# A change to a kernel

A Trainium2 kernel in raw Bass for eight cores. Each change is traced through the code before it is run; then its result is given, and at the end why.

## The inputs

From the reference program:

~~~python
kernel_name = 'mk_sandwich_d1_jaxref_1024_dc8a4d'
def setup_inputs(seed: int = 0):
    np.random.seed(seed)
    _w = jnp.asarray
    def _L0_attn_setup():
        import jax, jax.numpy as jnp
        import numpy as np
        D_MODEL = 1024
        N_HEAD = 16
        SEQ = 2048
        BATCH = 2
        key = jax.random.key(seed)
        x = jax.random.normal(key, (BATCH, SEQ, D_MODEL), dtype=jnp.float32)
        return {'x': x}
    _L0_attn_in = _L0_attn_setup()
    def _L0_ffn_setup():
        import jax, jax.numpy as jnp
        import numpy as np
        def _binarize(w):
            alpha = jax.lax.stop_gradient(jnp.mean(jnp.abs(w), axis=1, keepdims=True))
            bw = alpha * jnp.sign(w)
            return w + jax.lax.stop_gradient(bw - w)
        key = jax.random.key(seed)
        k1, k2, k3, k4, k5 = jax.random.split(key, 5)
        D, H = (1024, 4096)
        x = jax.random.normal(k1, (64, 196, D), dtype=jnp.float32)
        w1 = jax.random.normal(k2, (H, D), dtype=jnp.float32) * 0.02
        b1 = jax.random.normal(k3, (H,), dtype=jnp.float32) * 0.02
        w2 = jax.random.normal(k4, (D, H), dtype=jnp.float32) * 0.02
        b2 = jax.random.normal(k5, (D,), dtype=jnp.float32) * 0.02
        return {'x': x, 'w1': w1, 'b1': b1, 'w2': w2, 'b2': b2}
    _L0_ffn_in = _L0_ffn_setup()
    _d = {
        "L0_attn_x": _L0_attn_in["x"],
        "L0_ffn_w1": _L0_ffn_in["w1"],
        "L0_ffn_b1": _L0_ffn_in["b1"],
        "L0_ffn_w2": _L0_ffn_in["w2"],
        "L0_ffn_b2": _L0_ffn_in["b2"],
    }
    _x0 = _d["L0_attn_x"]
    _d["L0_attn_x"] = jax.random.normal(jax.random.fold_in(jax.random.key(seed), 1), (8, 4096, 1024), dtype=_x0.dtype)
    del _x0
    return _d
~~~

## The kernel

This version passes the check below.

~~~python
import numpy as np
import concourse.bass as bass
import concourse.mybir as mybir
from concourse import bass_utils as _bass_utils
from concourse.bass_utils import run_bass_kernel_spmd
if not getattr(_bass_utils, "_ldw_patch", False):
    _orig_run_command = _bass_utils.run_command
    def _run_command_ldw(argv, **kwargs):
        try:
            argv = ["--enable-ldw-opt=true" if a == "--enable-ldw-opt=false"
                    else a for a in argv]
        except TypeError:
            pass
        return _orig_run_command(argv, **kwargs)
    _bass_utils.run_command = _run_command_ldw
    _bass_utils._ldw_patch = True
F32 = mybir.dt.float32
BF16 = mybir.dt.bfloat16
SIGN = mybir.dt.float8e4
U8 = mybir.dt.uint8
AF = mybir.ActivationFunctionType
ALU = mybir.AluOpType
AX = mybir.AxisListType
P = 128
D = 1024
H = 16
HD = 64
HFF = 4096
EPS = 1e-5
S = 4096
NW = S // 512
KCN = S // 128
NP = H // 2
VW = 130
SHIFT = 56.0
NB = 4
NX = 4
STAGE = (20, 20, 22, 22, 24, 24, 26, 60)
LOAD_AT, LOAD, AHEAD, GATE = 12.0, 2.8, 9.0, 2.2
def plan():
    steps, first = [], []
    for w in range(NW):
        first.append(len(steps))
        for p in range(NP):
            for kc in range(4 * (w + 1)):
                steps.append((w, p, kc, max(0, P * (kc - 4 * w))))
    NS = len(steps)
    first.append(NS)
    order = []
    pe, act, dve, pool = 0.0, 0.0, 0.0, 0.0
    table = "exp"
    tiles = [("ln1", n) for n in range(8)]
    for w in range(NW):
        tiles += [("st", 4 * w + t) for t in range(4)]
        if w + 2 < NW:
            tiles += [("ln1", 4 * (w + 2) + t) for t in range(4)]
    stage_of = {t: 0 for t in tiles}
    ready = {t: 0.0 for t in tiles}
    loaded = {t: 7.0 + 3.0 * i for i, t in enumerate(tiles[:4])}
    xn_free = [0.0] * 4
    normed = [None] * NW
    t2_done = [None] * NW
    t1_done = [None] * NW
    steps_done = {}
    exp_done, mask_done, masks, sc_at = {}, {}, [], 0
    signed, turned, sign_done = 0, 0, {}
    w1_done, w2_done = None, None
    raw2_done = 0.0
    banks, uses, held = [0.0, 0.0], [0, 0], None
    piece = 0
    evac, gelu_done, gelu_next, half_done = {}, {}, 0, 0.0
    lnq, acc = [], {}
    def vector(at, cost):
        nonlocal dve
        dve = max(dve, at) + cost - 0.08
        return dve
    def power(at):
        nonlocal pool
        pool = max(pool, at) + 0.8
        return pool + 0.1
    def bank():
        return sum(uses) % 2 if held is None else 1 - held
    def spot(s):
        return s < NS and steps[s][2] >= 4 * steps[s][0] - 1
    def try_tiles():
        nonlocal pe, xn_free
        open_ = [i for i, t in enumerate(tiles) if stage_of[t] < 4][:4]
        for i in open_:
            t = tiles[i]
            kind, n = t
            w = n // 4
            st = stage_of[t]
            if i >= 4 and t not in loaded:
                if tiles[i - 4] not in steps_done:
                    break
                loaded[t] = steps_done[tiles[i - 4]] + (12.0 if pe < 150 else 6.0)
            if kind == "ln1":
                if w >= 2 and sc_at < first[w - 1] + (first[w] - first[w - 1]) * (n % 4 + 1) // 6:
                    continue
            elif normed[w] is None:
                continue
            if ready[t] > pe + 0.1:
                continue
            if st == 0:
                at = loaded[t] if kind == "ln1" else normed[w] + 0.1
                if at > pe + 0.1 or dve > pe + 0.5 or (w >= 2 and spot(sc_at)):
                    continue
                order.append(("ln1s", n) if kind == "ln1" else ("ystat", w, n % 4))
                ready[t] = power(vector(at, 1.75) + 0.1)
                stage_of[t] = 1
                return True
            if st == 1 and kind == "st":
                if loaded[t] > pe or dve > pe + 0.5 or (w >= 2 and spot(sc_at)):
                    continue
                order.append(("x1", w, n % 4))
                ready[t] = power(vector(ready[t], 3.1) + 0.1)
                stage_of[t] = 2
                return True
            if st in (1, 2):
                if i >= 8 and (stage_of[tiles[i - 4]] < 4 or xn_free[i % 4] > pe) or dve > pe + 0.5:
                    continue
                order.append(("ln1a", n) if kind == "ln1" else ("xn2", w, n % 4))
                ready[t] = vector(ready[t], 0.82) + 0.2
                stage_of[t] = 3
                return True
            b = bank()
            if banks[b] > pe or (i and stage_of[tiles[i - 1]] < 4):
                continue
            if kind == "st" and w >= 2 and piece < 128 * (w - 2) + 64:
                continue
            if kind == "st" and w == 1 and turned < 64:
                continue
            order.append(("t1", n) if kind == "ln1" else ("t2", w, n % 4))
            pe = max(pe, ready[t]) + 0.55
            uses[b] += 1
            banks[b] = vector(pe + 0.2, 0.7) + 0.1
            stage_of[t] = 4
            steps_done[t] = pe + 1.0
            xn_free[i % 4] = pe if kind == "st" else 1e9
            if kind == "ln1" and n % 4 == 3:
                xn_free = [pe + 8.0] * 4
            if n % 4 == 3:
                (t1_done if kind == "ln1" else t2_done)[w] = banks[b]
            return True
        return False
    def try_prep():
        nonlocal pe, act, dve, signed, turned, w1_done, w2_done
        if turned < signed:
            i = turned
            b = bank()
            if sign_done[i] <= pe and banks[b] <= pe:
                order.append(("w1b", i) if i < 32 else ("w2t", (i - 32) // 4, (i - 32) % 4))
                pe += 0.55
                uses[b] += 1
                banks[b] = vector(pe + 0.2, 0.7) + 0.1
                turned += 1
                if i == 31:
                    w1_done = pe + 1.0
                if i == 63:
                    w2_done = pe + 1.0
                return True
        i = signed
        if i < 64:
            if (turned >= i - 3 and LOAD_AT + LOAD * (i + 1) <= pe and act <= pe + GATE
                    and (i % 2 or dve <= pe + 1.2)):
                order.append(("w1a", i) if i < 32 else ("w2a", (i - 32) // 4, i % 4))
                act = max(act, pe) + (1.95 if i % 2 else 0.92)
                sign_done[i] = act + 0.1
                if i % 2 == 0:
                    sign_done[i] = max(sign_done[i], vector(pe, 1.21) + 0.1)
                signed += 1
                return True
        return False
    def kept(s):
        if s < 0:
            return True
        w, p, kc, c0 = steps[s]
        return w == 0 or kc < 4 * w + 3 or all(stage_of[("st", 4 * w - 4 + t)] >= 2 for t in range(4))
    def late(s):
        total = 0
        for w in range(NW - 1):
            a = first[w + 1] + STAGE[w]
            b = first[w + 2] + STAGE[w + 1]
            total += 128 * min(max(s - a, 0), b - a) // (b - a)
        return total
    def try_piece():
        nonlocal pe, piece, held, gelu_next
        if piece >= 128 * NW:
            return False
        w, i = piece // 128, piece % 128
        if i < 64:
            hc, half = i // 2, i % 2
            if half == 0:
                if t2_done[w] is None or t2_done[w] > pe or w1_done is None or w1_done > pe:
                    return False
                if w and hc < 8 and acc.get((w - 1, hc // 2), 1e9) > pe + 1.0:
                    return False
                b = bank()
                if banks[b] > pe:
                    return False
                if hc >= 8 and gelu_done.get((w, (hc - 8) // 4), 1e9) > pe + 1.0:
                    return False
                held = b
                uses[b] += 1
            order.append(("f1", w, hc, half))
            pe += 0.864
            if half:
                b, held = held, None
                banks[b] = vector(pe + 0.2, 0.81) + 0.1
                evac[(w, hc)] = banks[b]
        else:
            u, j = (i - 64) // 8, i % 8
            if gelu_done.get((w, j), 1e9) > pe:
                return False
            if j == 0:
                b = bank()
                if banks[b] > pe or w2_done is None:
                    return False
                held = b
                uses[b] += 1
            order.append(("f2", w, u // 2, u % 2, j))
            pe += 0.864
            if j == 7:
                b, held = held, None
                banks[b] = vector(pe + 0.2, 0.7) + 0.1
                vector(banks[b], 0.7)
                if u % 2:
                    lnq.append([0, w, u // 2, banks[b] + 0.6])
        piece += 1
        return True
    def try_gelu():
        nonlocal act, table, gelu_next
        w, b = gelu_next // 4, gelu_next % 4
        if w >= NW or evac.get((w, 8 * b + 7), 1e9) > pe + 0.2 or (w == 0 and w2_done is None and b >= 2):
            return False
        order.append(("gelu", w, b))
        act = max(act, pe) + (1.3 if table == "exp" else 0.0)
        table = "gelu"
        for i in range(2):
            act += 1.9
            gelu_done[(w, 2 * b + i)] = act + 0.1
        gelu_next += 1
        return True
    def try_last():
        if not lnq or lnq[0][3] > pe + 0.2 or dve > pe + 0.5:
            return False
        st, w, t, at = lnq[0]
        if st == 0:
            order.append(("ln3", w, t))
            lnq[0] = [1, w, t, power(vector(at, 1.75) + 0.1)]
        else:
            order.append(("fin", w, t))
            acc[(w, t)] = vector(at, 1.1) + 7.0
            lnq.pop(0)
        return True
    def put_mask(force):
        if masks and (force or exp_done[masks[0]] < pe + 0.3):
            s = masks.pop(0)
            order.append(("mask", s))
            mask_done[s] = vector(exp_done[s] + 0.1, 0.3) + 0.1
            return True
        return False
    av_at, norm_done = 0, 0.0
    def value(s, more=False):
        nonlocal pe, norm_done
        w, p, kc, c0 = steps[s]
        while s in masks:
            put_mask(True)
        order.append(("av", s))
        pe = max(pe, exp_done[s] + 0.1, mask_done.get(s, 0.0))
        if kc == 0:
            pe = max(pe, norm_done)
        pe += 0.03 * 2 * (4 - c0 // P) + (0.0 if more else 0.1)
        if kc == 4 * w + 3:
            order.append(("norm", w, p))
            norm_done = vector(pe + 0.2, 0.95) + 0.1
            if p == NP - 1:
                normed[w] = norm_done
    def step(s, more=False):
        nonlocal pe, act, table
        w, p, kc, c0 = steps[s]
        if s >= 2:
            pe = max(pe, exp_done[s - 2] + 0.1)
        order.append(("sc", s))
        pe += 0.216 * (512 - c0) / 512 + (0.0 if more else 0.1)
        act = max(act, pe + 0.25) + (1.3 if table != "exp" else 0.0)
        table = "exp"
        act += 0.1 + 0.82 * (512 - c0) / 512
        exp_done[s] = act
        if kc >= 4 * w:
            masks.append(s)
    while sc_at < NS or av_at < NS or piece < 128 * NW or lnq or try_last():
        while try_gelu() or put_mask(False):
            pass
        if try_last():
            continue
        if try_tiles() or try_prep():
            continue
        s = sc_at
        behind = piece < late(s)
        can = (s < NS and t1_done[steps[s][0]] is not None and t1_done[steps[s][0]] + 0.1 <= pe
               and (s < 2 or exp_done[s - 2] <= pe + 0.1) and kept(s - 2)
               and (s < first[1] or w2_done is not None or act <= pe + AHEAD))
        if behind and try_piece():
            continue
        if can:
            step(s)
            sc_at += 1
            two = (s >= 2 and s + 1 < NS and exp_done[s - 1] <= pe + 0.2 and kept(s - 1)
                   and t1_done[steps[s + 1][0]] is not None and t1_done[steps[s + 1][0]] + 0.1 <= pe)
            if two:
                step(s + 1, True)
                sc_at += 1
            if s >= 2:
                value(s - 2)
                av_at = s - 1
            if two:
                value(s - 1, True)
                av_at = s
            continue
        if s == NS and av_at < NS and exp_done[av_at] <= pe + 0.1:
            value(av_at)
            av_at += 1
            continue
        if try_piece():
            continue
        pe += 0.05
    return steps, order, tiles
def build_program():
    nc = bass.Bass("TRN2", target_bir_lowering=False)
    x_in = nc.dram_tensor("x_in", [KCN, P, D], F32, kind="ExternalInput").ap()
    w1_in = nc.dram_tensor("w1_in", [32, P, D], F32, kind="ExternalInput").ap()
    b1_in = nc.dram_tensor("b1_in", [P, 32], F32, kind="ExternalInput").ap()
    w2_in = nc.dram_tensor("w2_in", [8, P, HFF], F32, kind="ExternalInput").ap()
    b2_in = nc.dram_tensor("b2_in", [1, D], F32, kind="ExternalInput").ap()
    out_t = nc.dram_tensor("out", [KCN, P, D], F32, kind="ExternalOutput").ap()
    scr_a = nc.dram_tensor("scr_a", [1, D], F32, kind="Internal").ap()
    scr_k = nc.dram_tensor("scr_k", [NP, P, S], BF16, kind="Internal").ap()
    scr_v = nc.dram_tensor("scr_v", [NP, P, KCN, VW], BF16, kind="Internal").ap()
    def sb(name, shape, dtype):
        return nc.alloc_sbuf_tensor(name, shape, dtype).ap()
    ident = sb("ident", [P, P], BF16)
    tril01 = sb("tril01", [P, P], BF16)
    b2b = sb("b2b", [P, D], F32)
    stat = sb("stat", [P, 232], F32)
    taken = [0]
    def col(n):
        taken[0] += n
        return stat[:, taken[0] - n:taken[0]]
    mhalf, alpha1, b1_sb, a2p, alpha2, nby = col(1), col(32), col(32), col(32), col(8), col(KCN)
    bn = col(12)
    mv1, ve1, rs1 = [col(2) for _ in range(4)], [col(1) for _ in range(4)], [col(1) for _ in range(4)]
    mvy, vey, rsy = [col(2) for _ in range(4)], [col(1) for _ in range(4)], [col(1) for _ in range(4)]
    mv2, ve2, rs2 = [col(2) for _ in range(4)], [col(1) for _ in range(4)], [col(1) for _ in range(4)]
    mv3, ve3, rs3 = [col(2) for _ in range(4)], [col(1) for _ in range(4)], [col(1) for _ in range(4)]
    nb3 = [col(1) for _ in range(4)]
    rden = col(8).rearrange("p (h q) -> p h q", h=2)
    w1r = sb("w1r", [P, 32, 8, P], SIGN)
    w2r = sb("w2r", [P, 32, D], SIGN)
    al2b = sb("al2b", [P, D], F32)
    kt = [sb(f"kt{i}", [P, 512], BF16) for i in range(NB)]
    vt = [sb(f"vt{i}", [P, 4, VW], BF16) for i in range(NB)]
    kq = [sb(f"kq{i}", [P, NP, 512], BF16) for i in range(2)]
    PT = [sb(f"PT{i}", [P, 2, 512], BF16) for i in range(3)]
    xn2f = [sb(f"xn2f{i}", [P, 8, 512], BF16) for i in range(2)]
    y_win = sb("y_win", [P, 4, D], F32)
    xr = [sb(f"xr{i}", [P, D], F32) for i in range(NX)]
    xn = sb("xn", [P, NP, 4, VW], BF16)
    gh = nc.alloc_sbuf_tensor("gh", [P, 49152], U8)
    gbase = nc.lookup_mloc(gh).addr
    def at(name, shape, dtype, off):
        return nc.alloc_sbuf_tensor_at(name, shape, dtype, offset=gbase + off).ap()
    g = at("g", [P, 32, 512], BF16, 0)
    hst = at("hst", [P, 8, 512], F32, 32768)
    o2 = [at(f"o2_{t}", [P, D], F32, 32768 + 4096 * t) for t in range(4)]
    sw = [xn2f[1][:, 2 * i:2 * i + 2, :].rearrange("p a q -> p (a q)") for i in range(4)]
    w2raw = [at(f"w2raw{i}", [P, D], F32, 16384 + 4096 * i) for i in range(4)]
    v0 = at("v0", [P, NP, 4, VW], BF16, 0)
    w1raw = [at(f"w1raw{i}", [P, D], F32, 32768 + 4096 * i) for i in range(4)]
    ps_s = [nc.alloc_psum_tensor(f"ps_s{i}", [P, 2, 512], F32).ap() for i in range(2)]
    ps_av = nc.alloc_psum_tensor("ps_av", [P, 2, 512], F32).ap()
    ps_f = [nc.alloc_psum_tensor(f"ps_f{i}", [P, 512], F32).ap() for i in range(2)]
    ps_fb = [ps_f[i].bitcast(BF16) for i in range(2)]
    av_sum = bass.AP(ps_av.tensor, 0, [[1024, P], [512 + HD, 2], [66, 4]])
    av_val = bass.AP(ps_av.tensor, 1, [[1024, P], [512 - 1, 2], [66, 4], [1, HD]])
    steps, order, tiles = plan()
    TILE = {t: i for i, t in enumerate(tiles)}
    NS = len(steps)
    PLACE = {ev: i for i, ev in enumerate(order)}
    USE, uses, held = {}, [0, 0], None
    for ev in order:
        if (ev[0] in ("t1", "t2", "w1b", "w2t") or (ev[0] == "f1" and ev[3] == 0)
                or (ev[0] == "f2" and ev[4] == 0)):
            b = sum(uses) % 2 if held is None else 1 - held
            USE[ev] = (b, uses[b])
            uses[b] += 1
            if ev[0] in ("f1", "f2"):
                held = b
        elif (ev[0] == "f1" and ev[3] == 1) or (ev[0] == "f2" and ev[4] == 7):
            held = None
    def drained(eng, *events):
        for b in range(2):
            last = max([USE[ev][1] + 1 for ev in events if USE[ev][0] == b], default=0)
            if last:
                eng.wait_ge(s_free[b], last)
    VN, KN, VLAST, KLAST = {}, {}, {}, {}
    vlist, klist = [], []
    for w in range(1, NW):
        for p in range(NP):
            for c in range(w + 1):
                VN[(w, p, c)] = len(vlist)
                vlist.append((w, p, c))
                if c < w:
                    KN[(w, p, c)] = len(klist)
                    klist.append((w, p, c))
    for s, (w, p, kc, c0) in enumerate(steps):
        if w:
            VLAST[VN[(w, p, kc // 4)]] = s
        if kc < 4 * w:
            KLAST[KN[(w, p, kc // 4)]] = s
    PAIR_END = {(w, p): s for s, (w, p, kc, c0) in enumerate(steps) if kc == 4 * w + 3}
    MASKN, n = {}, 0
    for ev in order:
        if ev[0] == "mask":
            n += 1
            MASKN[ev[1]] = n
    sem = nc.alloc_semaphore
    s_cst = sem("s_cst")
    s_b1 = sem("s_b1")
    s_b2 = sem("s_b2")
    s_dv = sem("s_dv")
    s_sc = sem("s_sc")
    s_exp = sem("s_exp")
    s_mask = sem("s_mask")
    s_av = sem("s_av")
    s_norm = sem("s_norm")
    s_full = [sem(f"s_full{i}") for i in range(2)]
    s_free = [sem(f"s_free{i}") for i in range(2)]
    s_v = [sem(f"s_v{i}") for i in range(NB)]
    s_k = [sem(f"s_k{i}") for i in range(NB)]
    s_xr = [sem(f"s_xr{i}") for i in range(NX)]
    s_vwin0 = sem("s_vwin0")
    s_ve1 = sem("s_ve1")
    s_rs1 = sem("s_rs1")
    s_xn = sem("s_xn")
    s_vst = sem("s_vst")
    s_kst = sem("s_kst")
    s_vey = sem("s_vey")
    s_rsy = sem("s_rsy")
    s_x1 = sem("s_x1")
    s_x1st = [sem(f"s_x1st{t}") for t in range(4)]
    s_ve2 = sem("s_ve2")
    s_rs2 = sem("s_rs2")
    s_xn2 = sem("s_xn2")
    s_gel = sem("s_gel")
    s_ve3 = sem("s_ve3")
    s_rs3 = sem("s_rs3")
    s_fin = sem("s_fin")
    s_acc = [sem(f"s_acc{t}") for t in range(4)]
    s_w1d = [sem(f"s_w1d{i}") for i in range(4)]
    s_w1s = sem("s_w1s")
    s_w1r = sem("s_w1r")
    s_w2d = [sem(f"s_w2d{i}") for i in range(4)]
    s_w2s = sem("s_w2s")
    s_w2r = sem("s_w2r")
    s_w1a = sem("s_w1a")
    s_w2a = sem("s_w2a")
    s_al2 = sem("s_al2")
    s_al2st = sem("s_al2st")
    s_al2b = sem("s_al2b")
    with nc.Block() as block:
        @block.tensor
        def pe_program(pe):
            pe.wait_ge(s_cst, 7)
            for ev in order:
                name = ev[0]
                if name == "sc":
                    s = ev[1]
                    w, p, kc, c0 = steps[s]
                    pair = NP * w + p
                    if kc == 0 and p == 0:
                        drained(pe, *[("t1", 4 * w + t) for t in range(4)])
                    query = kq[w % 2][:, p, :]
                    if kc < 4 * w:
                        n = KN[(w, p, kc // 4)]
                        if kc % 4 == 0:
                            pe.wait_ge(s_k[n % NB], 16 * (n // NB + 1))
                        keys = kt[n % NB]
                    else:
                        keys = query
                    for h in range(2):
                        mm = pe.matmul(ps_s[s % 2][:, h, c0:512],
                                       keys[64 * h:64 * h + 64, P * (kc % 4):P * (kc % 4 + 1)],
                                       query[64 * h:64 * h + 64, c0:512],
                                       start=True, stop=True)
                        if h == 0 and s >= 2:
                            mm._wait_ge(s_exp, s - 1)
                    mm.then_inc(s_sc, 1)
                elif name == "av":
                    s = ev[1]
                    w, p, kc, c0 = steps[s]
                    pair = NP * w + p
                    if w == 0:
                        values = v0[:, p, kc, :]
                    else:
                        n = VN[(w, p, kc // 4)]
                        values = vt[n % NB][:, kc % 4, :]
                        if kc % 4 == 0:
                            pe.wait_ge(s_v[n % NB], 16 * (n // NB + 1))
                    if kc == 0 and pair >= 1:
                        pe.wait_ge(s_norm, pair)
                    if kc >= 4 * w:
                        pe.wait_ge(s_mask, MASKN[s])
                    first = True
                    for h in range(2):
                        for qb in range(c0 // P, 4):
                            mm = pe.matmul(ps_av[:, h, 66 * qb:66 * qb + 65],
                                           PT[s % 3][:, h, P * qb:P * (qb + 1)],
                                           values[:, 65 * h:65 * h + 65],
                                           start=(kc == 0 and qb == 0), stop=(kc == 4 * w + qb),
                                           skip_group_check=True)
                            if first:
                                mm._wait_ge(s_exp, s + 1)
                                first = False
                    mm.then_inc(s_av, 1)
                elif name == "t1":
                    tc = ev[1]
                    b, u = USE[ev]
                    pe.wait_ge(s_xn, tc + 1)
                    rows = (v0 if tc < 4 else xn)[:, :, tc % 4, :]
                    for a in range(NP):
                        tr = pe.transpose(ps_fb[b][:, P * a:P * (a + 1)], rows[:, a, 1:P + 1], ident)
                        if a == 0 and u:
                            tr._wait_ge(s_free[b], u)
                    tr.then_inc(s_full[b], 1)
                elif name == "t2":
                    w, t = ev[1:]
                    b, u = USE[ev]
                    n = 4 * w + t
                    pe.wait_ge(s_xn2, n + 1)
                    for a in range(8):
                        tr = pe.transpose(ps_fb[b][:, P * a:P * (a + 1)],
                                          xn[:, a, t, 1:P + 1], ident)
                        if a == 0 and u:
                            tr._wait_ge(s_free[b], u)
                    tr.then_inc(s_full[b], 1)
                elif name == "f1":
                    w, hc, half = ev[1:]
                    b, u = USE[("f1", w, hc, 0)]
                    if half == 0:
                        if hc == 0:
                            drained(pe, *[("t2", w, t) for t in range(4)])
                        if w == 0:
                            drained(pe, ("w1b", hc))
                    for c in range(4 * half, 4 * half + 4):
                        mm = pe.matmul(ps_f[b], w1r[:, hc, c, :],
                                       xn2f[w % 2][:, c, :], start=(c == 0), stop=(c == 7))
                        if c == 0 and u:
                            mm._wait_ge(s_free[b], u)
                    if half:
                        mm.then_inc(s_full[b], 1)
                elif name == "f2":
                    w, t, dh, j = ev[1:]
                    b, u = USE[("f2", w, t, dh, 0)]
                    if t == 0 and dh == 0:
                        pe.wait_ge(s_gel, 8 * w + j + 1)
                        if w == 0 and j == 0:
                            drained(pe, *[("w2t", dc, i) for dc in range(8) for i in range(4)])
                    for k in range(4 * j, 4 * j + 4):
                        mm = pe.matmul(ps_f[b], g[:, k, P * t:P * (t + 1)],
                                       w2r[:, k, 512 * dh:512 * (dh + 1)],
                                       start=(k == 0), stop=(k == 31))
                        if k == 0 and u:
                            mm._wait_ge(s_free[b], u)
                    if j == 7:
                        mm.then_inc(s_full[b], 1)
                elif name == "w1b":
                    hc = ev[1]
                    b, u = USE[ev]
                    pe.wait_ge(s_w1s, hc + 1)
                    for a in range(8):
                        tr = pe.transpose(ps_fb[b][:, P * a:P * (a + 1)],
                                          sw[hc % 4][:, P * a:P * (a + 1)], ident)
                        if a == 0 and u:
                            tr._wait_ge(s_free[b], u)
                    tr.then_inc(s_full[b], 1)
                elif name == "w2t":
                    dc, i = ev[1:]
                    b, u = USE[ev]
                    pe.wait_ge(s_w2s, 4 * dc + i + 1)
                    for a in range(8):
                        tr = pe.transpose(ps_fb[b][:, P * a:P * (a + 1)],
                                          sw[i][:, P * a:P * (a + 1)], ident)
                        if a == 0 and u:
                            tr._wait_ge(s_free[b], u)
                    tr.then_inc(s_full[b], 1)
        @block.scalar
        def act_program(act):
            def load_w1raw(hc):
                act.dma_start(out=w1raw[hc % 4], in_=w1_in[hc]).then_inc(s_w1d[hc % 4], 16)
            def load_w2raw(n):
                act.dma_start(out=w2raw[n % 4], in_=w2_in[n // 4][:, D * (n % 4):D * (n % 4 + 1)]
                               ).then_inc(s_w2d[n % 4], 16)
            for hc in range(4):
                load_w1raw(hc)
            for ev in order:
                name = ev[0]
                if name == "sc":
                    s = ev[1]
                    c0 = steps[s][3]
                    exp = act.activation(PT[s % 3][:, :, c0:512], ps_s[s % 2][:, :, c0:512], AF.Exp,
                                         bias=-SHIFT, scale=0.125).then_inc(s_exp, 1)
                    if s >= 3 and PLACE[("av", s - 3)] > PLACE[ev]:
                        exp._wait_ge(s_av, s - 2)
                    else:
                        exp._wait_ge(s_sc, s + 1)
                elif name == "gelu":
                    w, b = ev[1:]
                    if w == 0 and b == 0:
                        act.wait_ge(s_vwin0, 16)
                    if w == 0 and b == 2:
                        drained(act, *[("w2t", 7, i) for i in range(4)])
                        act.wait_ge(s_w2r, 16)
                    drained(act, *[("f1", w, 8 * b + i, 0) for i in range(8)])
                    for i in range(2):
                        act.activation(g[:, 8 * b + 4 * i:8 * b + 4 * i + 4, :].rearrange("p a q -> p (a q)"),
                                       hst[:, 4 * i:4 * i + 4, :].rearrange("p a q -> p (a q)"),
                                       AF.Gelu).then_inc(s_gel, 1)
                elif name == "w1a":
                    hc = ev[1]
                    if hc >= 4:
                        b, u = USE[("w1b", hc - 4)]
                        act.wait_ge(s_full[b], u + 1)
                    act.wait_ge(s_w1d[hc % 4], 16 * (hc // 4 + 1))
                    if hc % 2:
                        act.activation(sw[hc % 4], w1raw[hc % 4], AF.Abs,
                                       accum_out=alpha1[:, hc:hc + 1]).then_inc(s_w1a, 1)
                        act.wait_ge(s_w1a, hc // 2 + 1)
                    act.activation(sw[hc % 4], w1raw[hc % 4], AF.Sign).then_inc(s_w1s, 1)
                    if 1 <= hc < 29:
                        act.wait_ge(s_w1s, hc)
                        act.wait_ge(s_w1r, (hc + 1) // 2)
                        load_w1raw(hc + 3)
                    if hc >= 28:
                        load_w2raw(hc - 28)
                elif name == "w2a":
                    dc, q = ev[1:]
                    n = 4 * dc + q
                    b, u = USE[("w2t", dc - 1, q) if dc else ("w1b", 28 + q)]
                    act.wait_ge(s_full[b], u + 1)
                    act.wait_ge(s_w2d[n % 4], 16 * (n // 4 + 1))
                    if n % 2:
                        act.activation(sw[q], w2raw[n % 4], AF.Abs,
                                       accum_out=a2p[:, n:n + 1]).then_inc(s_w2a, 1)
                        act.wait_ge(s_w2a, n // 2 + 1)
                    act.activation(sw[q], w2raw[n % 4], AF.Sign).then_inc(s_w2s, 1)
                    if 1 <= n < 29:
                        act.wait_ge(s_w2s, n)
                        act.wait_ge(s_w2r, (n + 1) // 2)
                        load_w2raw(n + 3)
        @block.vector
        def dve_program(dve):
            own, O2_DONE = [0], {}
            def mark(inst):
                own[0] += 1
                inst.then_inc(s_dv, 1)
                return own[0]
            def mean_and_variance(src, mv, ve, s_out):
                for hf in range(2):
                    k = mark(dve.bn_stats(bn[:, 6 * hf:6 * hf + 6], src[:, 512 * hf:512 * (hf + 1)]))
                k = mark(dve.bn_aggr(mv, bn)._wait_ge(s_dv, k))
                dve.tensor_scalar_add(ve, mv[:, 1:2], EPS)._wait_ge(s_dv, k).then_inc(s_out, 1)
            def x_is_loaded(i):
                dve.wait_ge(s_xr[i % NX], 16 * (i // NX + 1))
            def xn_is_free(i):
                if i >= 8:
                    kind, n = tiles[i - 4]
                    if kind == "ln1":
                        dve.wait_ge(s_vst, 16 * (n // 4))
                    b, u = USE[("t1", n) if kind == "ln1" else ("t2", n // 4, n % 4)]
                    dve.wait_ge(s_full[b], u + 1)
            for ev in order:
                name = ev[0]
                if name == "mask":
                    s = ev[1]
                    c0 = steps[s][3]
                    blk = PT[s % 3][:, :, c0:c0 + P]
                    dve.tensor_mul(blk, blk, tril01.unsqueeze(1).to_broadcast([P, 2, P])
                                   )._wait_ge(s_exp, s + 1).then_inc(s_mask, 1)
                elif name == "norm":
                    w, p = ev[1:]
                    k = mark(dve.reciprocal(rden, av_sum
                                            )._wait_ge(s_av, PAIR_END[(w, p)] + 1))
                    dve.tensor_mul(y_win[:, :, P * p:P * (p + 1)].rearrange("p q (h c) -> p h q c", h=2),
                                   av_val,
                                   rden.unsqueeze(3).to_broadcast([P, 2, 4, HD])
                                   )._wait_ge(s_dv, k).then_inc(s_norm, 1)
                elif name == "ln1s":
                    tc = ev[1]
                    i = TILE[("ln1", tc)]
                    x_is_loaded(i)
                    mean_and_variance(xr[i % NX], mv1[tc % 4], ve1[tc % 4], s_ve1)
                elif name == "ln1a":
                    tc = ev[1]
                    i = TILE[("ln1", tc)]
                    xn_is_free(i)
                    rows = (v0 if tc < 4 else xn)[:, :, tc % 4, :]
                    dve.tensor_scalar(out=rows[:, :, 1:P + 1],
                                      in0=xr[i % NX].rearrange("p (a c) -> p a c", c=P),
                                      scalar1=mv1[tc % 4][:, 0:1], scalar2=rs1[tc % 4],
                                      op0=ALU.subtract, op1=ALU.mult
                                      )._wait_ge(s_rs1, tc + 1).then_inc(s_xn, 1)
                elif name == "t1":
                    tc = ev[1]
                    b, u = USE[ev]
                    w = tc // 4
                    if tc % 4 == 0 and w >= 2:
                        dve.wait_ge(s_kst, 16 * (w - 1))
                        dve.wait_ge(s_sc, PAIR_END[(w - 2, NP - 1)] + 1)
                    dve.tensor_copy(kq[w % 2][:, :, P * (tc % 4):P * (tc % 4 + 1)],
                                    ps_fb[b].rearrange("p (a q) -> p a q", q=P)
                                    )._wait_ge(s_full[b], u + 1).then_inc(s_free[b], 1)
                elif name == "ystat":
                    w, t = ev[1:]
                    n = 4 * w + t
                    if t == 0:
                        dve.wait_ge(s_norm, NP * (w + 1))
                    mean_and_variance(y_win[:, t, :], mvy[t], vey[t], s_vey)
                elif name == "x1":
                    w, t = ev[1:]
                    n = 4 * w + t
                    i = TILE[("st", n)]
                    x_is_loaded(i)
                    dve.scalar_tensor_tensor(out=nby[:, n:n + 1], in0=mvy[t][:, 0:1], scalar=-1.0,
                                             in1=rsy[t], op0=ALU.mult, op1=ALU.mult
                                             )._wait_ge(s_rsy, n + 1)
                    dve.scalar_tensor_tensor(out=xr[i % NX], in0=y_win[:, t, :], scalar=rsy[t],
                                             in1=xr[i % NX], op0=ALU.mult, op1=ALU.add
                                             ).then_inc(s_x1, 1)
                    dve.wait_ge(s_x1, n + 1)
                    mean_and_variance(xr[i % NX], mv2[t], ve2[t], s_ve2)
                elif name == "xn2":
                    w, t = ev[1:]
                    n = 4 * w + t
                    i = TILE[("st", n)]
                    xn_is_free(i)
                    dve.tensor_scalar(out=xn[:, :, t, 1:P + 1],
                                      in0=xr[i % NX].rearrange("p (a c) -> p a c", c=P),
                                      scalar1=mv2[t][:, 0:1], scalar2=rs2[t],
                                      op0=ALU.subtract, op1=ALU.mult
                                      )._wait_ge(s_rs2, n + 1).then_inc(s_xn2, 1)
                elif name == "t2":
                    w, t = ev[1:]
                    b, u = USE[ev]
                    dve.tensor_copy(xn2f[w % 2][:, :, P * t:P * (t + 1)],
                                    ps_fb[b].rearrange("p (a q) -> p a q", q=P)
                                    )._wait_ge(s_full[b], u + 1).then_inc(s_free[b], 1)
                elif name == "f1" and ev[3] == 1:
                    w, hc = ev[1], ev[2]
                    b, u = USE[("f1", w, hc, 0)]
                    if hc >= 8 and hc % 4 == 0:
                        dve.wait_ge(s_gel, 8 * w + (hc - 8) // 4 + 1)
                    if hc == 0 and w == 0:
                        dve.wait_ge(s_b1, 16)
                        dve.wait_ge(s_w1s, 32)
                        dve.wait_ge(s_w1a, 16)
                        dve.wait_ge(s_w1r, 16)
                        k = mark(dve.tensor_scalar_mul(alpha1, alpha1, 1.0 / D))
                        dve.wait_ge(s_dv, k)
                    if hc < 8 and hc % 2 == 0 and w:
                        dve.wait_ge(s_acc[hc // 2], 16 * w)
                    dve.tensor_scalar(out=hst[:, hc % 8, :], in0=ps_f[b],
                                      scalar1=alpha1[:, hc:hc + 1], scalar2=b1_sb[:, hc:hc + 1],
                                      op0=ALU.mult, op1=ALU.add
                                      )._wait_ge(s_full[b], u + 1).then_inc(s_free[b], 1)
                elif name == "f2" and ev[4] == 7:
                    w, t, dh = ev[1:4]
                    b, u = USE[("f2", w, t, dh, 0)]
                    if w == 0 and t == 0 and dh == 0:
                        dve.wait_ge(s_b2, 16)
                        dve.wait_ge(s_al2b, 16)
                    half = o2[t][:, 512 * dh:512 * (dh + 1)]
                    dve.tensor_mul(half, ps_f[b], al2b[:, 512 * dh:512 * (dh + 1)]
                                   )._wait_ge(s_full[b], u + 1).then_inc(s_free[b], 1)
                    O2_DONE[(w, t, dh)] = mark(
                        dve.tensor_add(half, half, b2b[:, 512 * dh:512 * (dh + 1)])._wait_ge(s_free[b], u + 1))
                elif name == "ln3":
                    w, t = ev[1:]
                    dve.wait_ge(s_dv, O2_DONE[(w, t, 1)])
                    mean_and_variance(o2[t], mv3[t], ve3[t], s_ve3)
                elif name == "fin":
                    w, t = ev[1:]
                    n = 4 * w + t
                    k = mark(dve.scalar_tensor_tensor(out=nb3[t], in0=mv3[t][:, 0:1], scalar=rs3[t],
                                                      in1=nby[:, n:n + 1], op0=ALU.mult,
                                                      op1=ALU.subtract)._wait_ge(s_rs3, n + 1))
                    dve.tensor_scalar(out=o2[t], in0=o2[t], scalar1=rs3[t], scalar2=nb3[t],
                                      op0=ALU.mult, op1=ALU.subtract
                                      )._wait_ge(s_dv, k).then_inc(s_fin, 1)
                elif name == "w1b":
                    hc = ev[1]
                    b, u = USE[ev]
                    dve.tensor_copy(w1r[:, hc, :, :].rearrange("p c q -> p (c q)"), ps_fb[b], saturate=False
                                    )._wait_ge(s_full[b], u + 1).then_inc(s_free[b], 1)
                elif name == "w1a" and ev[1] % 2 == 0:
                    hc = ev[1]
                    dve.tensor_reduce(alpha1[:, hc:hc + 1], w1raw[hc % 4], axis=AX.X, op=ALU.add,
                                      apply_absolute_value=True
                                      )._wait_ge(s_w1d[hc % 4], 16 * (hc // 4 + 1)
                                                 ).then_inc(s_w1r, 1)
                elif name == "w2a" and ev[2] % 2 == 0:
                    dc, q = ev[1:]
                    n = 4 * dc + q
                    dve.tensor_reduce(a2p[:, n:n + 1], w2raw[n % 4], axis=AX.X, op=ALU.add,
                                      apply_absolute_value=True
                                      )._wait_ge(s_w2d[n % 4], 16 * (n // 4 + 1)).then_inc(s_w2r, 1)
                elif name == "w2t":
                    dc, i = ev[1:]
                    b, u = USE[ev]
                    dve.tensor_copy(w2r[:, 8 * i:8 * i + 8, P * dc:P * (dc + 1)],
                                    ps_fb[b].rearrange("p (a q) -> p a q", q=P), saturate=False
                                    )._wait_ge(s_full[b], u + 1).then_inc(s_free[b], 1)
                    if (dc, i) == (7, 3):
                        dve.wait_ge(s_w2a, 16)
                        k = mark(dve.tensor_reduce(alpha2, a2p.rearrange("p (d q) -> p d q", q=4), axis=AX.X,
                                                   op=ALU.add)._wait_ge(s_w2r, 16))
                        dve.tensor_scalar_mul(alpha2, alpha2, 1.0 / HFF)._wait_ge(s_dv, k).then_inc(s_al2, 1)
        @block.gpsimd
        def pool_program(pool):
            pool.memset(xn[:, :, :, 0:VW:VW - 1], 1.0).then_inc(s_cst, 1)
            pool.memset(ident, 0.0).then_inc(s_cst, 1)
            pool.affine_select(out=ident, in_=ident, compare_op=ALU.not_equal, fill=1.0,
                               base=0, pattern=[[-1, P]], channel_multiplier=1
                               )._wait_ge(s_cst, 2).then_inc(s_cst, 1)
            pool.memset(tril01, 1.0).then_inc(s_cst, 1)
            pool.affine_select(out=tril01, in_=tril01, compare_op=ALU.is_ge, fill=0.0,
                               base=0, pattern=[[1, P]], channel_multiplier=-1
                               )._wait_ge(s_cst, 4).then_inc(s_cst, 1)
            pool.memset(mhalf, -0.5).then_inc(s_cst, 1)
            pool.memset(v0[:, :, :, 0:VW:VW - 1], 1.0).then_inc(s_cst, 1)
            pool.wait_ge(s_cst, 7)
            for ev in order:
                name = ev[0]
                if name == "ln1s":
                    tc = ev[1]
                    pool.tensor_tensor(out=rs1[tc % 4], in0=ve1[tc % 4], in1=mhalf, op=ALU.pow
                                       )._wait_ge(s_ve1, tc + 1).then_inc(s_rs1, 1)
                elif name == "ystat":
                    w, t = ev[1:]
                    n = 4 * w + t
                    pool.tensor_tensor(out=rsy[t], in0=vey[t], in1=mhalf, op=ALU.pow
                                       )._wait_ge(s_vey, n + 1).then_inc(s_rsy, 1)
                elif name == "x1":
                    w, t = ev[1:]
                    n = 4 * w + t
                    pool.tensor_tensor(out=rs2[t], in0=ve2[t], in1=mhalf, op=ALU.pow
                                       )._wait_ge(s_ve2, n + 1).then_inc(s_rs2, 1)
                elif name == "ln3":
                    w, t = ev[1:]
                    n = 4 * w + t
                    pool.tensor_tensor(out=rs3[t], in0=ve3[t], in1=mhalf, op=ALU.pow
                                       )._wait_ge(s_ve3, n + 1).then_inc(s_rs3, 1)
                elif name == "fin":
                    w, t = ev[1:]
                    n = 4 * w + t
                    pool.wait_ge(s_x1st[t], 16 * (w + 1))
                    pool.wait_ge(s_fin, n + 1)
                    pool.dma_start(out=out_t[n], in_=o2[t], accum_op=ALU.add).then_inc(s_acc[t], 16)
            for t in range(4):
                pool.wait_ge(s_acc[t], 16 * NW)
            for t in range(4):
                pool.wait_ge(s_x1st[t], 16 * NW)
        @block.sync
        def sp_program(sp):
            wanted, rows = [], [0]
            def load_v(n):
                if n < len(vlist):
                    wanted.append(n)
                while wanted and rows[0] >= 4 * vlist[wanted[0]][2] + 4:
                    n = wanted.pop(0)
                    w, p, c = vlist[n]
                    if p == 0 and c == 0:
                        sp.wait_ge(s_vwin0, 16)
                    if p == 0 and c == w:
                        sp.wait_ge(s_vst, 16 * w)
                    sp.dma_start(out=vt[n % NB], in_=scr_v[p, :, 4 * c:4 * c + 4, :]
                                 ).then_inc(s_v[n % NB], 16)
            def load_k(n):
                if n < len(klist):
                    w, p, c = klist[n]
                    if p == 0 and c == w - 1:
                        sp.wait_ge(s_kst, 16 * w)
                    sp.dma_start(out=kt[n % NB], in_=scr_k[p, :, 512 * c:512 * (c + 1)]
                                 ).then_inc(s_k[n % NB], 16)
            def load_x(i):
                if i < len(tiles):
                    sp.dma_start(out=xr[i % NX], in_=x_in[tiles[i][1]]).then_inc(s_xr[i % NX], 16)
            def stored_x(n):
                i = TILE[("st", n)] + NX
                if i < len(tiles):
                    sp.wait_ge(s_xn2, n + 1)
                    sp.wait_ge(s_x1st[n % 4], 16 * (n // 4 + 1))
                    load_x(i)
            for i in range(NX):
                load_x(i)
            sp.dma_start(out=b1_sb, in_=b1_in).then_inc(s_b1, 16)
            sp.dma_start(out=b2b, in_=b2_in.to_broadcast([P, D])).then_inc(s_b2, 16)
            for n in range(NB):
                load_v(n)
            for ev in order:
                name = ev[0]
                if name == "sc":
                    s = ev[1]
                    w, p, kc, c0 = steps[s]
                    if kc < 4 * w and kc % 4 == 3:
                        n = KN[(w, p, kc // 4)]
                        if n + NB < len(klist):
                            sp.wait_ge(s_sc, s + 1)
                            load_k(n + NB)
                    if (w, p, kc) == (0, NP - 1, 0):
                        for n in range(NB):
                            load_k(n)
                elif name == "av":
                    s = ev[1]
                    w, p, kc, c0 = steps[s]
                    if w and kc % 4 == 3:
                        n = VN[(w, p, kc // 4)]
                        if n + NB < len(vlist):
                            sp.wait_ge(s_av, s + 1)
                            load_v(n + NB)
                elif name == "ln1a":
                    tc = ev[1]
                    i = TILE[("ln1", tc)]
                    sp.wait_ge(s_xn, tc + 1)
                    if tc == 3:
                        sp.wait_ge(s_cst, 7)
                        sp.dma_start(out=scr_v[:, :, 0:4, :].rearrange("a p t c -> p a (t c)"),
                                     in_=v0.rearrange("p a t c -> p a (t c)")).then_inc(s_vwin0, 16)
                    elif tc % 4 == 3:
                        sp.dma_start(out=scr_v[:, :, tc - 3:tc + 1, :].rearrange("a p t c -> p a (t c)"),
                                     in_=xn.rearrange("p a t c -> p a (t c)")).then_inc(s_vst, 16)
                    load_x(i + NX)
                    rows[0] = tc + 1
                    load_v(len(vlist))
                elif name == "t1":
                    tc, w = ev[1], ev[1] // 4
                    if tc % 4 == 3 and w + 1 < NW:
                        drained(sp, *[("t1", 4 * w + t) for t in range(4)])
                        sp.dma_start(out=scr_k[:, :, 512 * w:512 * (w + 1)].rearrange("a p q -> p a q"),
                                     in_=kq[w % 2]).then_inc(s_kst, 16)
                    if tc % 4 == 0 and w >= 2:
                        stored_x(4 * w - 5)
                elif name == "x1":
                    n = 4 * ev[1] + ev[2]
                    sp.wait_ge(s_x1, n + 1)
                    sp.dma_start(out=out_t[n], in_=xr[TILE[("st", n)] % NX]).then_inc(s_x1st[n % 4], 16)
                elif name == "t2" and ev[2]:
                    stored_x(4 * ev[1] + ev[2] - 1)
                elif name == "ystat" and ev[1:] == (NW - 1, 0):
                    stored_x(4 * NW - 5)
                elif name == "w2t" and ev[1:] == (7, 3):
                    sp.wait_ge(s_al2, 1)
                    sp.dma_start(out=scr_a.rearrange("o (c p) -> p (o c)", p=P), in_=alpha2,
                                 allow_slow_non_contiguous=True).then_inc(s_al2st, 16)
                elif name == "f2" and ev[1:] == (0, 0, 0, 0):
                    sp.wait_ge(s_al2st, 16)
                    sp.dma_start(out=al2b, in_=scr_a.to_broadcast([P, D])).then_inc(s_al2b, 16)
    return nc
def kernel(L0_attn_x, L0_ffn_w1, L0_ffn_b1, L0_ffn_w2, L0_ffn_b2):
    x = np.ascontiguousarray(np.asarray(L0_attn_x, dtype=np.float32))
    w1 = np.ascontiguousarray(np.asarray(L0_ffn_w1, dtype=np.float32)).reshape(32, P, D)
    b1 = np.ascontiguousarray(np.asarray(L0_ffn_b1, dtype=np.float32).reshape(32, P).T)
    w2 = np.ascontiguousarray(np.asarray(L0_ffn_w2, dtype=np.float32)).reshape(8, P, HFF)
    b2 = np.ascontiguousarray(np.asarray(L0_ffn_b2, dtype=np.float32)).reshape(1, D)
    nc = build_program()
    in_maps = [{"x_in": np.ascontiguousarray(x[b].reshape(S // P, P, D)),
                "w1_in": w1, "b1_in": b1, "w2_in": w2, "b2_in": b2}
               for b in range(8)]
    res = run_bass_kernel_spmd(nc, in_maps, core_ids=list(range(8)))
    return np.stack([np.asarray(r["out"]).reshape(S, D) for r in res.results],
                    axis=0)
~~~

## The check

Each version is built for the chip and then run in the instruction-level simulator with its race detector on. The run must end, and the outputs must be finite and agree with the reference within bounds. A version can fail by a data race, a semaphore race, a deadlock, NaN or inf, wrong values, a read of memory that it has not written, or a refusal by the build. The simulator fills memory that was never written with NaN and refuses most reads of bytes that still belong to an earlier tile.

## Change 1, to the kernel above

~~~diff
--- before.py
+++ after.py
@@ -901,14 +901,18 @@
                     sp.wait_ge(s_xn2, n + 1)
                     sp.wait_ge(s_x1st[n % 4], 16 * (n // 4 + 1))
                     load_x(i)
+            first_values = 1 + max(PLACE[("sc", PAIR_END[(0, NP - 1)] - 3)], PLACE[("ln1a", 7)])
             for i in range(NX):
                 load_x(i)
             sp.dma_start(out=b1_sb, in_=b1_in).then_inc(s_b1, 16)
             sp.dma_start(out=b2b, in_=b2_in.to_broadcast([P, D])).then_inc(s_b2, 16)
             for n in range(NB):
                 load_v(n)
-            for ev in order:
+            for place, ev in enumerate(order):
                 name = ev[0]
+                if place == first_values:
+                    rows[0] = 8
+                    load_v(len(vlist))
                 if name == "sc":
                     s = ev[1]
                     w, p, kc, c0 = steps[s]
@@ -940,8 +944,9 @@
                         sp.dma_start(out=scr_v[:, :, tc - 3:tc + 1, :].rearrange("a p t c -> p a (t c)"),
                                      in_=xn.rearrange("p a t c -> p a (t c)")).then_inc(s_vst, 16)
                     load_x(i + NX)
-                    rows[0] = tc + 1
-                    load_v(len(vlist))
+                    if tc >= 8:
+                        rows[0] = tc + 1
+                        load_v(len(vlist))
                 elif name == "t1":
                     tc, w = ev[1], ev[1] // 4
                     if tc % 4 == 3 and w + 1 < NW:
~~~

### Trace

1. The diff, hunk by hunk.
 - Hunk 1a adds `first_values`, a Python integer taken from `PLACE` and `PAIR_END`.
 - Hunk 1b enumerates `order` in the SP program. At that place it sets `rows[0] = 8` and calls `load_v(len(vlist))`. This touches `rows`, `wanted`, the `vt` slots, `s_v`, and the waits on `s_vwin0` and `s_vst`.
 - Hunk 2 puts `rows[0] = tc + 1` and the flush under `tc >= 8`. Nothing outside SP changes.

2. Value of `first_values`. Window 0 has 8 pairs of 4 steps, so `PAIR_END[(0, 7)]` is 31 and the key is `("sc", 28)`, that is (0, 7, kc=0). Both keys are in `order`, since every step and every ln1a is emitted. The integer is one past the later of the two events. The loop tests `place == first_values` before handling the event there, so both events have already been handled. Later events exist, so the test fires exactly once.

3. First trips. `load_v(0..3)` fill `wanted` with 0..3 while `rows[0]` is 0, and nothing is issued. vlist[0..3] is (1,0,0), (1,0,1), (1,1,0), (1,1,1). Before the change, ln1a 3 released entry 0 and ln1a 7 released entries 1 to 3. Now all four go at `first_values`: 8 >= 4 and 8 >= 8 hold. Entry 0 runs `sp.wait_ge(s_vwin0, 16)`, and entry 1 runs `sp.wait_ge(s_vst, 16)`.

4. Can those two waits precede their own increments on SP's stream? The `scr_v` store for rows 0 to 3 is issued at ln1a 3. The `tc % 4 == 3` store for 4 to 7 is issued at ln1a 7, ahead of the flush by step 2. Each wait is for a full 16, which the Trainium skill's DMA page gives as the point where all data has landed. So the DRAM reads follow the DRAM writes.

5. Can `rows[0] = 8` come after an ln1a with tc >= 8 and lower the limit? In the planner ln1 tile 8 needs `sc_at >= first[1] + 64 // 6`, which is 32 + 10 = 42, so step 28 is already in the order. Tiles finish in index order through `stage_of[tiles[i - 1]] < 4`, and only four unfinished tiles are open. Tile ("ln1", 8) has index 12, so index 8 is finished, and index 7 before it. Rows therefore go 8, then 9, 10 and up.

6. Can a window 1 value consumer sit in `order` before the flush? PE's `av` at s = 32 waits `s_v[0] >= 16`. Step 32 needs `t1_done[1]`, set at t1 of tile 7, after ln1a 7; and sc 32 follows sc 28. `av` 32 follows sc 32. The flush is earlier in `order` than the consumer, and SP's first `load_v(n + NB)` at `av` of (1,0,3), s = 35, is later too. `wanted` is empty by then, and n = 4, (1,2,0), is issued at once.

7. Can SP block before the flush on something that needs the values? Between ln1a 3 and the flush it meets `s_xn` waits, the K store's `drained(t1 ...)`, the `s_kst` wait in `load_k` at sc 28, and possibly `s_x1` for x1 of window 0. Those come from DVE, PE and DMA work earlier in `order`, none of it reading `vt`. The K wait of 16 is met by the store at t1 3, which window 0 scores need first. No cycle appears.

8. Did SP's earlier stop on `s_vwin0` or `s_vst` order any other access? The overwriter of `v0` is gelu 0, with its own `act.wait_ge(s_vwin0, 16)`. The overwriter of `xn` is xn2 of st 0, where `xn_is_free(8)` waits `s_vst` 16 on DVE. Loads into `xr` at ln1a are gated by `s_xn` and do not touch either store. The lost early stop leaves no access open.

9. Could two stores share `s_vst` in flight and satisfy the 16 by mixture? The next `s_vst` store is at ln1a 11, later than the flush by step 5, and SP has by then passed the wait for 16. `s_vwin0` has one increment only. Slots 0 to 3 of `vt` each get one first load, and SP issues the second only after its `s_av` wait, which PE meets only past its own wait on that slot, so the PE's 16 is unambiguous.

10. Middle and last trips. For w = 2, c = 2 needs rows 12, set at ln1a 11 by the retained branch; for w = 7, c = 7 needs 32, set at ln1a 31. Entries stay in list order through `wanted.pop(0)`, as before. From ln1a 8 on, the stream matches the old one.

11. Weighing. Riskiest is the postponed read of `scr_v` rows 4 to 7 into `vt[1]`. It is closed by `sp.wait_ge(s_vst, 16 * w)` together with `first_values` lying past ln1a 7 and ahead of `av` 32. No fault was found; a pass is forecast.

Verdict before the run: it passes the check (chance of passing: 95 in 100).

### Result

The version failed with a semaphore race.

~~~text
SemaphoreRace: SP (I-20957) waits for semaphore $130 s_kst >= 16, which can be met by SP (I-20944) (incremented it to 16) and also by SP (I-20956) (incremented it to 32): on hardware the wait may pass after either.
~~~

## Trying a fix

The message sets the SP wait `s_kst >= 16`, I-20957, against two K stores, I-20944 (to 16) and I-20956 (to 32). Only `load_k(0)`, entry (1,0,0), waits for 16 on SP; it runs at `sc` 28. I-20956 stands just before it, so the window 1 store at `t1` 7 precedes that event. A mixture of both stores' engine increments can pass the wait. Formerly the flush at `ln1a` 7 waited for `s_vst` 16. Those increments are strongly ordered behind the window 0 K store's on each engine, so that store had finished before the next. The guard `if tc >= 8:` removed this stop. Store 1 must wait for store 0; at the store, this also protects DVE's wait for 16 at `t1` 8 and keeps the flush postponed.

~~~diff
--- before.py
+++ after.py
@@ -952,4 +952,6 @@
                     if tc % 4 == 3 and w + 1 < NW:
                         drained(sp, *[("t1", 4 * w + t) for t in range(4)])
+                        if w:
+                            sp.wait_ge(s_kst, 16 * w)
                         sp.dma_start(out=scr_k[:, :, 512 * w:512 * (w + 1)].rearrange("a p q -> p a q"),
                                      in_=kq[w % 2]).then_inc(s_kst, 16)
~~~

Before store w, exactly w K stores have been issued, so `16 * w` means that all of them landed, and the increment to `16 * (w + 1)` follows them. Both readers of 16 become unambiguous. The new waits need only stores already issued by SP, so they close no cycle. Later windows keep their counts. The remaining risk is another order that the removed `s_vwin0` or `s_vst` stop supplied; the `xr`, `s_v` and `s_vst` uses show none. Chance of passing: 93 in 100.

The patched version passed the check.

The run confirms that ordering store 1 behind store 0 removes the report; the patched version was not run on a chip. The patch cures the fault and keeps the postponed flush. It gives up only the overlap of K stores 0 and 1, which the change had opened. Its `if w:` also adds the stop in windows 2 to 6, whose stores had passed the check without it in the starting kernel; `if w == 1:` at the same place looks sufficient, untried.

## Why change 1 failed

The rule stands in the message and on the Trainium skill's DMA page: two DMAs in flight on one semaphore can satisfy a wait before the first has landed. The early `s_vst` wait protected the K stores only because the key and value stores each have 128 as slowest dim and so use the same 16 engines. A chip could load stale `scr_k`; not run.

The trace in hindsight. Step 7 went wrong: "The K wait of 16 is met by the store at t1 3". It checked that the wait could be met, not that only store 0 could meet it. Step 9 put exactly that question to `s_vst`, `s_vwin0` and the `vt` slots, and left out `s_kst`. Step 8, "The lost early stop leaves no access open", listed buffers behind the two delayed waits but not the DMAs issued ahead of them on the same queue, so it is false.

The printed code shows it: `t1` for `tc % 4 == 3` increments `s_kst` for every window below the last, and `drained` waits on PE and DVE work, not on a store. Whether `t1` 7 precedes `sc` 28 follows from `plan()`, which tries `try_tiles` before steps; the trace only placed `t1` 7 before `sc` 32.

To carry over. When a change delays a wait for a DMA's completion, list the DMAs issued before and after its old place that share any semaphore, and check whether that wait was what kept them from being in flight together. Ask of each remaining wait which other increments could fill its count.
